# A change to a kernel

A Trainium2 kernel in raw Bass. Each change is traced through the code before it is run; then its result is given, and at the end why.

## The inputs

From the reference program:

~~~python
kernel_name = 'mk_conv_preact_d4_conv_nchw8_r2_9cd7cc'
~~~

The reference program's inputs, by name, type and shape:

~~~text
x: float32 [16, 8, 256, 256]
L1_conv_ln_gamma: float32 [128]
L1_conv_ln_beta: float32 [128]
L1_conv_in_proj_w: float32 [512, 128]
L1_conv_conv_w: float32 [256, 1, 4]
L1_conv_conv_b: float32 [256]
L1_conv_x_proj_w: float32 [72, 256]
L1_conv_dt_proj_w: float32 [256, 8]
L1_conv_dt_proj_b: float32 [256]
L1_conv_A_log: float32 [256, 32]
L1_conv_D: float32 [256]
L1_conv_out_proj_w: float32 [128, 256]
L2_conv_weight: float32 [8, 8, 3, 3]
L2_conv_bias: float32 [8]
L3_conv_weight: float32 [8, 8, 3, 3]
L3_conv_bias: float32 [8]
~~~

## The kernel

This version passes the check below. Parts that the changes do not touch are left out, as marked.

~~~python
from contextlib import ExitStack
import concourse.bass as bass
from concourse import mybir
F32 = mybir.dt.float32
BF16 = mybir.dt.bfloat16
ALU = mybir.AluOpType
ACT = mybir.ActivationFunctionType
P = 128
B, C, H, W = 16, 8, 256, 256
R = 4
TH, TW = H // R, W // R
L = TH * TW
BAND = H // (P // C)
NB = H // BAND
BANDS = BAND // R
T = 512
NC = L // T
TROWS = T // TW
CB = T // W
DI = 256
NH = DI // P
S = 32
DTR = 8
TAPS = 4
PAD = TAPS - 1
XR = 2 * S + DTR
ER = 2 * 3 * C
BORDER = -2.0
EPS = 1e-5
RING = 2
# ... lines 31 to 82 stand in the diff
    with ExitStack() as ctx:
        def sb(name, shape, dt=F32):
            return ctx.enter_context(nc.sbuf_tensor(name, shape, dt))
        def ps(name, shape):
            return ctx.enter_context(nc.psum_tensor(name, shape, F32))
        def sem(name):
            return ctx.enter_context(nc.semaphore(name))
        center_m = sb("center_m", [P, P])
        mean_m = sb("mean_m", [P, P])
        ident = sb("ident", [P, P])
        group_m = sb("group_m", [P, P])
        group_z = sb("group_z", [P, P])
        halo_keep = sb("halo_keep", [P, 4])
        select = sb("select", [3 * S, S * P], BF16)
        w_x = sb("w_x", [P, TAPS, DI])
        w_z = sb("w_z", [P, DI])
        w_xp = sb("w_xp", [P, NH, XR])
        w_dt = sb("w_dt", [2 * S + DTR, DI])
        w_out = sb("w_out", [P, NH, P])
        conv_bias = sb("conv_bias", [P, NH])
        dt_bias = sb("dt_bias", [P, NH])
# ... lines 104 to 107 left out
        w_main = [sb(f"w_main{n}", [P, 3, P]) for n in range(2)]
        w_edge = [sb(f"w_edge{n}", [ER + 1, P]) for n in range(2)]
        eps_col = sb("eps_col", [P, 1])
# ... lines 111 to 113 left out
        x1 = sb("x1", [P, L])
        z = sb("z", [P, L])
        padded = sb("padded", [P, NB + 2, W + 2])
        edge = sb("edge", [2 * S, 2, T])
        stats = sb("stats", [P, 4, NC, 6])
        mv = sb("mv", [P, 4, 2])
        g_mean = sb("g_mean", [P, 4])
        g_dev = sb("g_dev", [P, 4])
        g_var = sb("g_var", [P, 4])
        g_log = sb("g_log", [P, 4])
# ... lines 124 to 127 left out
        g1 = sb("g1", [P, T])
        x2 = sb("x2", [P, 2, T])
        u_ln = sb("u_ln", [P, PAD + T])
        cen = sb("cen", [P, T])
        sq = sb("sq", [P, T])
        rstd = sb("rstd", [P, T])
        xz = sb("xz", [P, 2, NH, T])
        xc = sb("xc", [P, 2, NH, T])
        zs = sb("zs", [P, 2, NH, T])
        dt = sb("dt", [P, 2, NH, T])
        dtx = sb("dtx", [P, 2, NH, T])
        rest = sq[0:2 * S, :]
        parts = sb("parts", [2 * S, 3, T], BF16)
        dt_rows = cen
        b_parts = sb("b_parts", [3 * S, 2, T], BF16)
        c_parts = sb("c_parts", [3 * S, 2, T], BF16)
# ... lines 144 to 155 stand in the diff
        select_in = sem("select_in")
# ... lines 157 to 164 stand in the diff
        x1_in = sem("x1_patch_in")
        st = sem("group_stats")
        gs = sem("group_norm_steps")
        ga = sem("group_rstd")
        g1_done = sem("g1_done")
        base_done = sem("x1_plus_g1")
        x2_out = sem("x2_chunk_out")
# ... lines 172 to 179 left out
        silu_done = sem("silu_done")
        hi_done = sem("part_hi")
# ... lines 182 to 188 left out
        b_cast = sem("b_broadcast")
        c_cast = sem("c_broadcast")
        u_made = sem("state_input")
        a_made = sem("decay")
        c_copied = sem("c_copied")
        h_done = sem("h_done")
        kept = sem("carry_kept")
        hc_done = sem("hc_done")
        summed = sem("y_summed")
        skip_done = sem("y_plus_skip")
# ... lines 199 to 209 stand in the diff
            if name in ("raw_first", "x1_first"):
                return ("raw_first", "x1_first").index(name)
            if name in ("z0_last", "z1_last"):
                return 2 + 3 * B + ("z0_last", "z1_last").index(name)
            return b * 3 + 2 + ("joint", "z1", "x1").index(name)
# ... lines 215 to 224 stand in the diff
            at = c * S + s - n
# ... lines 226 to 232 stand in the diff
        def _(sp):
            def load(dst, src):
                sp.dma_start(dst, src).then_inc(weights_in, 16)
# ... lines 236 to 274 left out
            def load_x1(number):
                sp.wait_ge(x1_rows_out, number * (BANDS * 16) + BANDS * 16)
# ... lines 277 to 279 left out
            def move_parts(b, c):
                sp.wait_ge(lo_done, chunk(b, c + 1))
# ... lines 282 to 295 stand in the diff
            def z_source(k):
                return x2_dram.rearrange("t p w -> t (p w)").rearrange("(g l) (m v) -> l m g v", l=BANDS, v=W)[k]
            def load_edge(b, n, k, conv="conv"):
# ... lines 299 to 312 stand in the diff
                        sp.dma_start(out_rows(image, k * R + r), rows).then_inc(stored, 16)
            def out_rows(image, r):
                return out[bass.ds(image, 1)].rearrange("o c (g r) w -> r (o c) g w", r=BAND)[r]
            sp.wait_ge(setup_p, SETUP_P)
            sp.wait_ge(setup_v, SETUP_V)
# ... lines 318 to 325 left out
            sp.sem_inc(stored, BAND * 16)
            with sp.Fori(0, B) as b:
                image_ahead, image_behind = sp.snap((b + 1) % B), sp.snap((b + (B - 1)) % B)
                for c in range(NC):
                    for s in range(S):
# ... lines 331 to 340 stand in the diff
                        if (c, s) == X1_LOAD:
                            sp.wait_ge(base_done, chunk(b, NC - 1))
                            load_x1(b + 1)
                        for n in range(2):
                            if (c, s) == PADDED_AT[n]:
# ... lines 346 to 357 stand in the diff
                    load_edge(B, n, k, "conv_last")
            store_output(B, B - 1, "conv_last")
            sp.wait_ge(stored, (B + 2) * BAND * 16)
        @block.gpsimd
        def _(pool):
            pool.memset(w_edge[0][:, :], 0.0).then_inc(edge_zero, 1)
            pool.memset(w_edge[1][:, :], 0.0).then_inc(edge_zero, 1)
            pool.memset(raw[:, :, :], 0.0).then_inc(setup_p, 1)
# ... lines 366 to 377 stand in the diff
            pool.tensor_tensor(x2[:, 0], x1[:, 0:T], g1[:, :], ALU.add).then_inc(base_done, 1)
            scale_tokens(0, -1)
# ... lines 380 to 394 left out
        def _(act):
            act.preload_act_table_set(LOG_EXP)
            act.wait_ge(weights_in, N_WEIGHTS * 16)
            act.activation(a_neg[:, :], a_neg[:, :], ACT.Exp).then_inc(setup_a, 1)
            act.wait_ge(select_in, 16)
            act.activation(select[:, :], x1[0:3 * S, :], ACT.Copy).then_inc(setup_a, 1)
# ... lines 401 to 418 stand in the diff
                    act.activation(u_ln[:, 0:PAD], u_ln[:, T:T + PAD], ACT.Copy).then_inc(carry_u, 1)
                else:
                    act.memzero(u_ln[:, 0:PAD]).then_inc(carry_u, 1)
                act.wait_ge(carry_u, chunk(b, c + 1))
                act.wait_ge(scaled, chunk(b, c + 1))
# ... lines 424 to 454 stand in the diff
            def keep(b, c, s):
                act.wait_ge(h_done, state(b, c, s, NH))
                act.activation(carry[:, :, s:s + 1], h[:, s % RING, :, T - 1:T], ACT.Copy).then_inc(kept, 1)
# ... lines 458 to 474 left out
            with act.Fori(0, B) as b:
                for c in range(NC):
                    act.wait_ge(dt_done, chunk(b, c))
# ... lines 478 to 490 stand in the diff
                            centered(b, c)
                        if s == VAR + 1:
                            token_rstd(b, c)
# ... lines 494 to 512 stand in the diff
                                group_rstd(b, name)
            group_rstd(B, "z0_last")
            group_rstd(B, "z1_last")
        @block.tensor
        def _(pe):
            pe.wait_ge(weights_in, N_WEIGHTS * 16)
            pe.wait_ge(setup_v, SETUP_V)
# ... lines 520 to 532 stand in the diff
                group_product(b, name, lambda n: mv[:, n, 0:1])
            def group_var(b, name):
                pe.wait_ge(gs, norm_number(b, name) * GS + 4)
                take_scratch(b, "gn_var", name)
                group_product(b, name, lambda n: g_var[:, n:n + 1])
# ... lines 538 to 613 stand in the diff
                    for s in range(S):
# ... lines 615 to 635 stand in the diff
            def own(ins):
                nonlocal steps
# ... lines 638 to 668 left out
            def group_local(b, name):
                lo, hi = NORMS[name]
                dve.wait_ge(st, norm_number(b, name) + 1)
                dve.memset(spare[:, :], 0.0)
                for n in range(lo, hi):
                    last = dve.bn_aggr(mv[:, n, :], stats[:, n, :, :])
                last.then_inc(gs, 1)
# ... lines 676 to 684 stand in the diff
                dve.wait_ge(gs, at + 3)
                dve.tensor_tensor(g_var[:, lo:hi], g_dev[:, lo:hi], mv[:, lo:hi, 1], ALU.add).then_inc(gs, 1)
            def group_shift(b, name):
                lo, hi = NORMS[name]
# ... lines 689 to 708 left out
            def dilate(number, k, step):
# ... lines 710 to 731 left out
                elif step == 5 + has_halo:
                    ins = dve.tensor_tensor(vmax[:, :, 0:W].rearrange("p r (q w) -> p r q w", q=R),
                                            top.rearrange("p r (w q) -> p r q w", q=R),
                                            raw[:, k * R + 1:(k + 1) * R + 1, :].rearrange("p r (w q) -> p r q w", q=R),
                                            ALU.add)
                else:
                    return
# ... lines 739 to 745 stand in the diff
                normed(Z0 + n, padded[:, 1:NB + 1, 1:W + 1].rearrange("p g (w q) -> p g q w", q=R),
# ... lines 747 to 759 stand in the diff
            def make_u(b, c, s):
                if s == 0:
                    dve.wait_ge(dtx_done, chunk(b, c))
                dve.wait_ge(b_cast, state(b, c, s))
                dve.wait_ge(h_done, state(b, *behind(c, s, RING), NH))
                dve.tensor_tensor(u_in[:, s % RING], dtx[:, c % 2],
                                  b_ps[:, s % 2:s % 2 + 1, :].broadcast_to([P, NH, T]), ALU.mult).then_inc(u_made, 1)
            def scan(b, c, s):
                r = s % RING
                dve.wait_ge(hc_done, state(b, *behind(c, s, RING)))
                if (c or s >= RING) and (c < NC - 1 or s < RING):
                    dve.wait_ge(kept, kept_state(b, *behind(c, s, RING)))
                dve.wait_ge(u_made, state(b, c, s))
# ... lines 773 to 783 stand in the diff
            def softplus_sum(b, c):
                dve.wait_ge(ln_done, chunk(b, c + 1))
                dve.tensor_tensor(dt[:, (c + 1) % 2], xz[:, 0], xz[:, 1], ALU.add).then_inc(dt_done, 1)
            def dt_times_x(b, c):
                dve.wait_ge(dt_done, chunk(b, c + 1))
# ... lines 789 to 811 stand in the diff
            halo_scales(0)
            for k in range(BANDS):
                for step in range(len(DIL_SLOTS)):
                    dilate(0, k, step)
            dve.wait_ge(x1_in, C * 16)
            for k in range(NC):
                last = x1_stats(k)
# ... lines 819 to 830 left out
            with dve.Fori(0, B) as b:
                make_u(b, 0, 0)
                for c in range(NC):
                    for s in range(S):
# ... lines 835 to 851 stand in the diff
                                dve.wait_ge(raw_in, (b + 2) * 3 * 16)
                            raw_stats(s - RAW_STATS[1])
                        if c == Z_STATS[0] and 0 <= s - Z_STATS[1] < NC:
                            if s == Z_STATS[1]:
                                dve.wait_ge(z_in, (b + 1) * BANDS * 16)
                            last = z_stats(Z0, s - Z_STATS[1])
# ... lines 858 to 860 left out
                        if c == X1_STATS[0] and 0 <= s - X1_STATS[1] < NC:
                            if s == X1_STATS[1]:
                                dve.wait_ge(x1_in, (b + 2) * C * 16)
                            last = x1_stats(s - X1_STATS[1])
# ... lines 865 to 874 left out
                        for n in range(2):
                            if PADDED_AT[n] == (c, s):
# ... lines 877 to 891 stand in the diff
            last.then_inc(st, 1)
            for n, name in enumerate(("z0_last", "z1_last")):
                group_local(B, name)
# ... lines 895 to 899 left out
def tables():
# ... lines 901 to 903 left out
    group_z = (in_comb[:, None] == in_comb[None, :]) / 32
# ... lines 905 to 933 left out
    for n, (w, bias) in enumerate(((L2_conv_weight, L2_conv_bias), (L3_conv_weight, L3_conv_bias))):
# ... lines 935 to 953 left out
~~~

## The check

Each version is built for the chip and then run in the instruction-level simulator with its race detector on. The run must end, and the outputs must be finite and agree with the reference within bounds. A version can fail by a data race, a semaphore race, a deadlock, NaN or inf, wrong values, a read of memory that it has not written, or a refusal by the build. The simulator fills memory that was never written with NaN and refuses most reads of bytes that still belong to an earlier tile.

## Change 1, to the kernel above

~~~diff
--- before.py
+++ after.py
@@ -31,52 +31,57 @@
 LAG = 3
 GS = 5
 LOG_EXP = "natural_log_exp_and_others"
-CENTER, VAR, OUT, XPROJ = 0, 2, 4, 19
-X_AT, Z_AT, DT_AT = (6, 9), (12, 14), (22, 24)
-BLOCKS = (16, 26, 29)
+CENTER, VAR, OUT = 0, 2, 4
+X_AT, Z_AT = ((5, 6, 7, 8), (10, 11, 12, 13)), ((15,), (17,))
+XPROJ, DT_AT = (20, 21), ((24,), (26,))
+SKIP, GATE, RESIDUAL, STORE_X2, BASE = OUT - 2, OUT - 1, OUT + 1, OUT + 2, OUT + 5
+SILU = Z_AT[-1][-1] + 2
+SOFTPLUS = DT_AT[-1][-1] + 2
+MOVE_PARTS = XPROJ[-1] + 5
+PLACES = ((14, 16, 18, 19), (22, 23, 25, 27), (29, 31, S + 2, S + 2))
 CONV_AT = {}
 for n, places in enumerate((((1, 0), (1, 1), (1, 2), (2, 0), (2, 1), (2, 2), (3, 0), (3, 1)),
-                            ((4, 1), (4, 2), (5, 0), (5, 1), (5, 2), (6, 0), (7, 0), (7, 1)))):
+                            ((4, 0), (4, 1), (4, 2), (5, 0), (5, 1), (5, 2), (6, 0), (7, 0)))):
     for k, (c, place) in enumerate(places):
-        CONV_AT[n, k] = (c, BLOCKS[place])
-MEAN_AT = {"joint": (0, 26), "z1": (3, 29), "x1": (6, 26)}
-VAR_AT = {"joint": (0, 28), "z1": (4, 16), "x1": (6, 28)}
-DIL_SLOTS = (1, 4, 8, 12, 15, 19, 22)
-PADDED_AT = ((0, 31), (4, 19))
-RAW_STATS, Z_STATS, X1_STATS = (0, 6), (0, 18), (6, 18)
-BASE, X1_LOAD = 8, (6, 9)
+        CONV_AT[n, k] = [c * S + s for s in PLACES[place]]
+MEAN_AT = {"joint": (0, 22), "z1": (3, 30), "x1": (6, 24)}
+VAR_AT = {"joint": (0, 24), "z1": (4, 2), "x1": (6, 26)}
+DIL_SLOTS = (6, 8, 10, 12, 15, 17, 19)
+PADDED_AT = ((0, 27), (4, 5))
+LOAD_Z = (0, STORE_X2 + 1)
+RAW_STATS, Z_STATS, X1_STATS = (0, 6), (0, 14), (6, 16)
+X1_LOAD = (6, BASE + 1)
 RAW, Z0, Z1, X1 = range(4)
 NORMS = {"raw_first": (RAW, RAW + 1), "x1_first": (X1, X1 + 1), "joint": (RAW, Z0 + 1), "z1": (Z1, Z1 + 1),
          "x1": (X1, X1 + 1), "z0_last": (Z0, Z0 + 1), "z1_last": (Z1, Z1 + 1)}
 def tensor_extras(c, s):
-    work = []
-    for name, at in (("center", CENTER), ("var", VAR), ("xproj", XPROJ)):
-        if s == at:
-            work.append((1, (name, c)))
-    if s == OUT and c > 0:
-        work.append((1, ("out", c - 1)))
+    at_state = {("center", c): [CENTER], ("var", c): [VAR], ("out", c): [OUT, OUT], ("xproj", c): XPROJ}
     for half in range(NH):
-        if s in (X_AT[half], X_AT[half] + 1):
-            work.append((s - X_AT[half], ("x", c, half)))
-        if s == Z_AT[half]:
-            work.append((1, ("z", c, half)))
-        if s == DT_AT[half]:
-            work.append((1, ("dt", c, half)))
-    for (n, k), (at_c, at_s) in CONV_AT.items():
-        if at_c == c and s in (at_s, at_s + 1):
-            work.append((s - at_s, ("conv", n, k)))
+        at_state["x", c, half] = X_AT[half]
+        at_state["z", c, half] = Z_AT[half]
+        at_state["dt", c, half] = DT_AT[half]
+    work = [(part, use) for use, states in at_state.items() for part, at in enumerate(states) if at == s]
+    for (n, k), states in CONV_AT.items():
+        work += [(part, ("conv", n, k)) for part, at in enumerate(states) if at == c * S + s]
     for name in MEAN_AT:
         if MEAN_AT[name] == (c, s):
-            work.append((1, ("gn_mean", name)))
+            work.append((0, ("gn_mean", name)))
         if VAR_AT[name] == (c, s):
-            work.append((1, ("gn_var", name)))
+            work.append((0, ("gn_var", name)))
     return work
+def n_parts(use):
+    return {"x": TAPS, "conv": 4, "conv_last": 4, "out": NH, "out_last": NH, "xproj": NH}.get(use[0], 1)
+def bank_of(use):
+    return 0 if use[0] in ("center", "var", "x", "z", "xproj", "dt") else 1
 FIRST_USES = [("gn_mean", "raw_first"), ("gn_var", "raw_first"), ("gn_mean", "x1_first"), ("gn_var", "x1_first"),
               ("center", -1), ("var", -1), ("x", -1, 0), ("x", -1, 1), ("z", -1, 0), ("z", -1, 1), ("xproj", -1),
               ("dt", -1, 0), ("dt", -1, 1)]
-USES = [use for c in range(NC) for s in range(S) for part, use in tensor_extras(c, s) if part] + [("out", NC - 1)]
-LAST_USES = ([("gn_mean", "z0_last"), ("gn_var", "z0_last")] + [("conv_last", 0, k) for k in range(NC)]
+BODY_USES = [use for c in range(NC) for s in range(S) for part, use in tensor_extras(c, s)
+             if part == n_parts(use) - 1]
+LAST_USES = ([("out_last", 0), ("gn_mean", "z0_last"), ("gn_var", "z0_last")] + [("conv_last", 0, k) for k in range(NC)]
              + [("gn_mean", "z1_last"), ("gn_var", "z1_last")] + [("conv_last", 1, k) for k in range(NC)])
+BY_BANK = [[[use for use in uses if bank_of(use) == bank] for uses in (FIRST_USES, BODY_USES, LAST_USES)]
+           for bank in range(2)]
 def build(nc, x, scan_w, conv_w, const, out):
     x1_dram = nc.dram_tensor("x1_dram", (C, TH, R, R, TW), F32, kind="Internal").ap()
     x2_dram = nc.dram_tensor("x2_dram", (TH, P, TW), F32, kind="Internal").ap()
@@ -144,12 +149,13 @@
         u_in = sb("u_in", [P, RING, NH, T])
         h = sb("h", [P, RING, NH, T])
         hc = sb("hc", [P, RING, NH, T])
+        a = sb("a", [P, RING, NH, T])
         c_sb = sb("c_sb", [P, RING, T])
         carry = sb("carry", [P, NH, S])
-        scratch = ps("scratch", [P, T])
+        proj_ps = ps("proj_ps", [P, T])
+        side_ps = ps("side_ps", [P, T])
         b_ps = ps("b_ps", [P, 2, T])
-        c_ps = ps("c_ps", [P, T])
-        a_ps = ps("a_ps", [P, NH, T])
+        c_ps = ps("c_ps", [P, 2, T])
         y_ps = ps("y_ps", [P, NH, T])
         weights_in = sem("weights_in")
         edge_zero = sem("edge_weights_zero")
@@ -157,8 +163,10 @@
         setup_v = sem("setup_v")
         setup_a = sem("setup_a")
         setup_p = sem("setup_p")
-        filled = sem("scratch_filled")
-        emptied = sem("scratch_emptied")
+        proj_filled = sem("proj_ps_filled")
+        proj_emptied = sem("proj_ps_emptied")
+        side_filled = sem("side_ps_filled")
+        side_emptied = sem("side_ps_emptied")
         raw_in = sem("raw_in")
         dil = sem("dilation_steps")
         x1_rows_out = sem("x1_rows_out")
@@ -199,11 +207,12 @@
         gated = sem("y_gated")
         block = ctx.enter_context(nc.Block())
         def used(b, *use):
-            if use in FIRST_USES:
-                return FIRST_USES.index(use) + 1
-            if use in LAST_USES:
-                return len(FIRST_USES) + B * len(USES) + LAST_USES.index(use) + 1
-            return b * len(USES) + len(FIRST_USES) + USES.index(use) + 1
+            first, body, last = BY_BANK[bank_of(use)]
+            if use in first:
+                return first.index(use) + 1
+            if use in last:
+                return len(first) + B * len(body) + last.index(use) + 1
+            return b * len(body) + len(first) + body.index(use) + 1
         def read(b, *use):
             return used(b, *use) + 1
         def norm_number(b, name):
@@ -215,10 +224,10 @@
         def chunk(b, c, n=1):
             return (b * NC + (c + 1)) * n
         def state(b, c, s, n=1):
-            return (b * (NC * S) + (c * S + s + 1 + RING)) * n
+            return (b * (NC * S) + (c * S + s + 1 + LAG)) * n
         def start_ahead(engine, *semaphores, n=1):
             for semaphore in semaphores:
-                engine.sem_inc(semaphore, RING * n)
+                engine.sem_inc(semaphore, LAG * n)
         def kept_state(b, c, s):
             return b * ((NC - 1) * S) + (c * S + s + 1)
         def behind(c, s, n):
@@ -226,7 +235,7 @@
             return at // S, at % S
         N_WEIGHTS = 33
         SETUP_V = 4 + TAPS + 2 * (9 + 6)
-        SETUP_P = 4
+        SETUP_P = 8
         DIL_AT = [4 + 6 * (k + 1) + 1 + (k == BANDS - 1) for k in range(BANDS)]
         DIL = DIL_AT[-1]
         @block.sync
@@ -282,14 +291,16 @@
                 for k in range(3):
                     for rows, to in ((slice(0, S), b_parts), (slice(S, 2 * S), c_parts)):
                         sp.dma_start(to[k * S:(k + 1) * S, (c + 1) % 2, :], parts[rows, k, :]).then_inc(parts_in, 16)
-            def store_x2(b, c):
-                sp.wait_ge(emptied, read(b, "out", c))
-                if c == 0:
+            def store_x2(b, use):
+                c = use[1]
+                sp.wait_ge(side_emptied, read(b, *use))
+                if c == 1:
                     sp.wait_ge(z_in, b * (BANDS * 16) + BANDS * 16)
-                sp.dma_start(x2_dram[c * TROWS:(c + 1) * TROWS].rearrange("t p w -> p t w"),
-                             x2[:, c % 2].rearrange("p (t w) -> p t w", w=TW)).then_inc(x2_out, 16)
+                at = (c - 1) % NC
+                sp.dma_start(x2_dram[at * TROWS:(at + 1) * TROWS].rearrange("t p w -> p t w"),
+                             x2[:, (c + 1) % 2].rearrange("p (t w) -> p t w", w=TW)).then_inc(x2_out, 16)
             def load_z(b):
-                sp.wait_ge(x2_out, b * (NC * 16) + 16)
+                sp.wait_ge(x2_out, chunk(b, 0, 16) + 16)
                 for k in range(BANDS):
                     sp.dma_start(z[k * C * R:(k + 1) * C * R, :].rearrange("p (g w) -> p g w", g=NB),
                                  z_source(k)).then_inc(z_in, 16)
@@ -299,14 +310,14 @@
                 if k < 2:
                     sp.wait_ge(padded_done, b * 2 + n + 1)
                 else:
-                    sp.wait_ge(filled, used(b, conv, n, k - 2))
+                    sp.wait_ge(side_filled, used(b, conv, n, k - 2))
                 for dw in range(3):
                     sp.dma_start(edge[dw * C:(dw + 1) * C, k % 2, :].rearrange("p (g w) -> p g w", w=W),
                                  padded[P - C * R + R - 1:P:R, CB * k:CB * (k + 1), dw:dw + W]).then_inc(edge_in[k % 2], 16)
                     sp.dma_start(edge[(3 + dw) * C:(4 + dw) * C, k % 2, :].rearrange("p (g w) -> p g w", w=W),
                                  padded[0:C * R:R, CB * k + 2:CB * (k + 1) + 2, dw:dw + W]).then_inc(edge_in[k % 2], 16)
             def store_output(b, image, conv="conv"):
-                sp.wait_ge(emptied, read(b, conv, 1, NC - 1))
+                sp.wait_ge(side_emptied, read(b, conv, 1, NC - 1))
                 for k in range(BANDS):
                     for r in range(R):
                         rows = raw[k * C * R + r:(k + 1) * C * R:R, 1:BAND + 1, :]
@@ -331,10 +342,11 @@
                         if (c, s) == (0, 0):
                             sp.wait_ge(stored, b * (BAND * 16) + BAND * 16)
                             load_raw(image_ahead)
+                        if s == STORE_X2:
+                            store_x2(b, ("out", c))
+                        if (c, s) == LOAD_Z:
                             load_z(b)
-                        if s == OUT + 2 and c > 0:
-                            store_x2(b, c - 1)
-                        if s == 24:
+                        if s == MOVE_PARTS:
                             move_parts(b, c)
                         if s == DIL_SLOTS[-1] and 1 <= c <= BANDS:
                             store_x1_rows(b + 1, c - 1)
@@ -346,12 +358,12 @@
                                 load_edge(b, n, 0)
                                 load_edge(b, n, 1)
                             for k in range(2, NC):
-                                if CONV_AT[n, k - 2] == (c, s - 1):
+                                if CONV_AT[n, k - 2][-1] + 1 == c * S + s:
                                     load_edge(b, n, k)
-                        if CONV_AT[1, NC - 1] == (c, s - 2):
+                        if CONV_AT[1, NC - 1][-1] + 2 == c * S + s:
                             store_output(b, image_behind)
-                store_x2(b, NC - 1)
             sp.wait_ge(stored, (B + 1) * BAND * 16)
+            store_x2(B, ("out_last", 0))
             load_z(B)
             for n in range(2):
                 for k in range(NC):
@@ -366,12 +378,14 @@
             pool.memset(padded[:, :, :], 0.0).then_inc(setup_p, 1)
             pool.memset(edge[:, :, :], 1.0).then_inc(setup_p, 1)
             pool.memset(z[:, :], 0.0).then_inc(setup_p, 1)
+            for nothing in (xc[:, 1], zs[:, 1], x2[:, 1, :], hc[:, :, :, :]):
+                pool.memset(nothing, 0.0).then_inc(setup_p, 1)
             def scale_tokens(b, c):
                 pool.wait_ge(rstd_done, chunk(b, c + 1))
                 pool.tensor_tensor(cen[:, :], cen[:, :], rstd[:, :], ALU.mult).then_inc(scaled, 1)
             def make_base(b, c):
                 pool.wait_ge(g1_done, chunk(b, c + 1))
-                pool.wait_ge(x2_out, chunk(b, c, 16))
+                pool.wait_ge(x2_out, chunk(b, c, 16) + 16)
                 at = (c + 1) % NC
                 pool.tensor_tensor(x2[:, at % 2], x1[:, at * T:(at + 1) * T], g1[:, :], ALU.add).then_inc(base_done, 1)
             pool.wait_ge(g1_done, 1)
@@ -401,18 +415,18 @@
             act.wait_ge(setup_v, 1)
             def group_rstd(b, name):
                 lo, hi = NORMS[name]
-                act.wait_ge(filled, used(b, "gn_var", name))
-                act.activation(g_log[:, lo:hi], scratch[:, 0:hi - lo], ACT.Ln, bias=eps_col[:, :]).then_inc(emptied, 1)
-                act.wait_ge(emptied, read(b, "gn_var", name))
+                act.wait_ge(side_filled, used(b, "gn_var", name))
+                act.activation(g_log[:, lo:hi], side_ps[:, 0:hi - lo], ACT.Ln, bias=eps_col[:, :]).then_inc(side_emptied, 1)
+                act.wait_ge(side_emptied, read(b, "gn_var", name))
                 act.activation(g_rstd[:, lo:hi], g_log[:, lo:hi], ACT.Exp, scale=-0.5).then_inc(ga, 1)
             def centered(b, c):
-                act.wait_ge(filled, used(b, "center", c))
-                act.activation(cen[:, :], scratch[:, :], ACT.Copy)
-                act.activation(sq[:, :], scratch[:, :], ACT.Square).then_inc(emptied, 1)
+                act.wait_ge(proj_filled, used(b, "center", c))
+                act.activation(cen[:, :], proj_ps[:, :], ACT.Copy)
+                act.activation(sq[:, :], proj_ps[:, :], ACT.Square).then_inc(proj_emptied, 1)
             def token_rstd(b, c):
-                act.wait_ge(filled, used(b, "var", c))
-                act.activation(rstd[:, :], scratch[:, :], ACT.Ln, bias=eps_col[:, :]).then_inc(emptied, 1)
-                act.wait_ge(emptied, read(b, "var", c))
+                act.wait_ge(proj_filled, used(b, "var", c))
+                act.activation(rstd[:, :], proj_ps[:, :], ACT.Ln, bias=eps_col[:, :]).then_inc(proj_emptied, 1)
+                act.wait_ge(proj_emptied, read(b, "var", c))
                 act.activation(rstd[:, :], rstd[:, :], ACT.Exp, scale=-0.5).then_inc(rstd_done, 1)
             def layer_norm(b, c):
                 if (c + 1) % NC:
@@ -424,31 +438,31 @@
                 act.activation(u_ln[:, PAD:], cen[:, :], ACT.Identity, bias=beta[:, :],
                                scale=gamma[:, :]).then_inc(u_done, 1)
             def copy_x(b, c, half):
-                act.wait_ge(filled, used(b, "x", c, half))
-                act.activation(xz[:, 0, half], scratch[:, :], ACT.Identity,
-                               bias=conv_bias[:, half:half + 1]).then_inc(emptied, 1)
+                act.wait_ge(proj_filled, used(b, "x", c, half))
+                act.activation(xz[:, 0, half], proj_ps[:, :], ACT.Identity,
+                               bias=conv_bias[:, half:half + 1]).then_inc(proj_emptied, 1)
             def copy_z(b, c, half):
-                act.wait_ge(filled, used(b, "z", c, half))
-                act.activation(xz[:, 1, half], scratch[:, :], ACT.Copy).then_inc(emptied, 1)
+                act.wait_ge(proj_filled, used(b, "z", c, half))
+                act.activation(xz[:, 1, half], proj_ps[:, :], ACT.Copy).then_inc(proj_emptied, 1)
             def silus(b, c):
-                act.wait_ge(emptied, read(b, "z", c, NH - 1))
+                act.wait_ge(proj_emptied, read(b, "z", c, NH - 1))
                 act.activation(xc[:, (c + 1) % 2], xz[:, 0], ACT.Silu)
                 act.activation(zs[:, (c + 1) % 2], xz[:, 1], ACT.Silu).then_inc(silu_done, 1)
                 act.preload_act_table_set(LOG_EXP)
             def split_hi(b, c):
-                act.wait_ge(filled, used(b, "xproj", c))
-                act.activation(dt_rows[2 * S:XR, :], scratch[2 * S:XR, :], ACT.Copy)
-                act.activation(parts[:, 0, :], scratch[0:2 * S, :], ACT.Copy).then_inc(hi_done, 1)
+                act.wait_ge(proj_filled, used(b, "xproj", c))
+                act.activation(dt_rows[2 * S:XR, :], proj_ps[2 * S:XR, :], ACT.Copy)
+                act.activation(parts[:, 0, :], proj_ps[0:2 * S, :], ACT.Copy).then_inc(hi_done, 1)
             def split_mid(b, c):
-                act.wait_ge(emptied, read(b, "xproj", c))
+                act.wait_ge(proj_emptied, read(b, "xproj", c))
                 act.activation(parts[:, 1, :], rest[:, :], ACT.Copy).then_inc(mid_done, 1)
             def softplus_in(b, c, half):
-                act.wait_ge(filled, used(b, "dt", c, half))
-                act.activation(xz[:, 0, half], scratch[:, :], ACT.Abs, bias=dt_bias[:, half:half + 1])
-                act.activation(xz[:, 1, half], scratch[:, :], ACT.Relu,
-                               bias=dt_bias[:, half:half + 1]).then_inc(emptied, 1)
+                act.wait_ge(proj_filled, used(b, "dt", c, half))
+                act.activation(xz[:, 0, half], proj_ps[:, :], ACT.Abs, bias=dt_bias[:, half:half + 1])
+                act.activation(xz[:, 1, half], proj_ps[:, :], ACT.Relu,
+                               bias=dt_bias[:, half:half + 1]).then_inc(proj_emptied, 1)
             def softplus_log(b, c):
-                act.wait_ge(emptied, read(b, "dt", c, NH - 1))
+                act.wait_ge(proj_emptied, read(b, "dt", c, NH - 1))
                 act.activation(xz[:, 0], xz[:, 0], ACT.Exp, scale=-1.0).then_inc(exp_done, 1)
                 act.wait_ge(exp_done, chunk(b, c + 1))
                 act.activation(xz[:, 0], xz[:, 0], ACT.Ln, bias=1.0).then_inc(ln_done, 1)
@@ -478,13 +492,13 @@
                     for s in range(S):
                         r = s % RING
                         for half in range(NH):
-                            act.wait_ge(h_done, state(b, *behind(c, s, 1), NH) - (NH - 1 - half))
+                            act.wait_ge(h_done, state(b, *behind(c, s, RING), NH) - (NH - 1 - half))
                             at = half * S + s
-                            act.activation(a_ps[:, half], dt[:, c % 2, half], ACT.Exp,
+                            act.activation(a[:, r, half], dt[:, c % 2, half], ACT.Exp,
                                            scale=a_neg[:, at:at + 1]).then_inc(a_made, 1)
                         act.wait_ge(c_cast, state(b, c, s))
                         act.wait_ge(hc_done, state(b, *behind(c, s, RING)))
-                        act.activation(c_sb[:, r], c_ps[:, :], ACT.Copy).then_inc(c_copied, 1)
+                        act.activation(c_sb[:, r], c_ps[:, s % 2], ACT.Copy).then_inc(c_copied, 1)
                         if (c or s) and (c < NC - 1 or s == 0):
                             keep(b, *behind(c, s, 1))
                         if s == CENTER + 1:
@@ -494,19 +508,19 @@
                         if s == VAR + 2:
                             layer_norm(b, c)
                         for half in range(NH):
-                            if s == X_AT[half] + 2:
+                            if s == X_AT[half][-1] + 1:
                                 copy_x(b, c, half)
-                            if s == Z_AT[half] + 1:
+                            if s == Z_AT[half][-1] + 1:
                                 copy_z(b, c, half)
-                            if s == DT_AT[half] + 1:
+                            if s == DT_AT[half][-1] + 1:
                                 softplus_in(b, c, half)
-                        if s == Z_AT[-1] + 1:
+                        if s == SILU:
                             silus(b, c)
-                        if s == XPROJ + 1:
+                        if s == XPROJ[-1] + 1:
                             split_hi(b, c)
-                        if s == XPROJ + 3:
+                        if s == XPROJ[-1] + 3:
                             split_mid(b, c)
-                        if s == DT_AT[-1] + 1:
+                        if s == SOFTPLUS:
                             softplus_log(b, c)
                         for name in VAR_AT:
                             if VAR_AT[name] == (c, s - 1):
@@ -520,13 +534,13 @@
             pe.wait_ge(setup_a, 2)
             pe.wait_ge(setup_p, SETUP_P)
             def take_scratch(b, *use):
-                pe.wait_ge(emptied, used(b, *use))
+                pe.wait_ge(proj_emptied if bank_of(use) == 0 else side_emptied, used(b, *use))
             def group_product(b, name, rhs):
                 lo, hi = NORMS[name]
                 for n in range(lo, hi):
-                    mm = pe.matmul(scratch[:, n - lo:n - lo + 1], (group_z if n in (Z0, Z1) else group_m)[:, :],
+                    mm = pe.matmul(side_ps[:, n - lo:n - lo + 1], (group_z if n in (Z0, Z1) else group_m)[:, :],
                                    rhs(n), start=True, stop=True, skip_group_check=True)
-                mm.then_inc(filled, 1)
+                mm.then_inc(side_filled, 1)
             def group_mean(b, name):
                 pe.wait_ge(gs, norm_number(b, name) * GS + 1)
                 take_scratch(b, "gn_mean", name)
@@ -538,76 +552,85 @@
             def center(b, c):
                 pe.wait_ge(g1_done, chunk(b, c + 1))
                 take_scratch(b, "center", c)
-                pe.matmul(scratch[:, :], center_m[:, :], g1[:, :], start=True, stop=True).then_inc(filled, 1)
+                pe.matmul(proj_ps[:, :], center_m[:, :], g1[:, :], start=True, stop=True).then_inc(proj_filled, 1)
             def variance(b, c):
                 take_scratch(b, "var", c)
-                pe.matmul(scratch[:, :], mean_m[:, :], sq[:, :], start=True, stop=True).then_inc(filled, 1)
-            def project_x(b, c, half, part):
-                if part == 0:
+                pe.matmul(proj_ps[:, :], mean_m[:, :], sq[:, :], start=True, stop=True).then_inc(proj_filled, 1)
+            def project_x(b, c, half, tap):
+                if tap == 0:
                     pe.wait_ge(u_done, chunk(b, c + 1))
                     take_scratch(b, "x", c, half)
-                for k in range(part * TAPS // 2, (part + 1) * TAPS // 2):
-                    mm = pe.matmul(scratch[:, :], w_x[:, k, half * P:(half + 1) * P], u_ln[:, k:k + T],
-                                   start=(k == 0), stop=(k == TAPS - 1), skip_group_check=True)
-                if part:
-                    mm.then_inc(filled, 1)
+                mm = pe.matmul(proj_ps[:, :], w_x[:, tap, half * P:(half + 1) * P], u_ln[:, tap:tap + T],
+                               start=(tap == 0), stop=(tap == TAPS - 1), skip_group_check=True)
+                if tap == TAPS - 1:
+                    mm.then_inc(proj_filled, 1)
             def project_z(b, c, half):
                 take_scratch(b, "z", c, half)
-                pe.matmul(scratch[:, :], w_z[:, half * P:(half + 1) * P], u_ln[:, PAD:],
-                          start=True, stop=True).then_inc(filled, 1)
-            def x_proj(b, c):
-                pe.wait_ge(silu_done, chunk(b, c + 1))
-                take_scratch(b, "xproj", c)
-                for half in range(NH):
-                    mm = pe.matmul(scratch[0:XR, :], w_xp[:, half, :], xc[:, (c + 1) % 2, half],
-                                   start=(half == 0), stop=(half == NH - 1))
-                mm.then_inc(filled, 1)
+                pe.matmul(proj_ps[:, :], w_z[:, half * P:(half + 1) * P], u_ln[:, PAD:],
+                          start=True, stop=True).then_inc(proj_filled, 1)
+            def x_proj(b, c, half):
+                if half == 0:
+                    pe.wait_ge(silu_done, chunk(b, c + 1))
+                    take_scratch(b, "xproj", c)
+                mm = pe.matmul(proj_ps[0:XR, :], w_xp[:, half, :], xc[:, (c + 1) % 2, half],
+                               start=(half == 0), stop=(half == NH - 1), skip_group_check=True)
+                if half == NH - 1:
+                    mm.then_inc(proj_filled, 1)
             def dt_proj(b, c, half):
                 pe.wait_ge(hi_done, chunk(b, c + 1))
                 take_scratch(b, "dt", c, half)
-                pe.matmul(scratch[:, :], w_dt[2 * S:XR, half * P:(half + 1) * P], dt_rows[2 * S:XR, :],
-                          start=True, stop=True).then_inc(filled, 1)
-            def out_proj(b, c):
-                pe.wait_ge(gated, chunk(b, c))
-                take_scratch(b, "out", c)
-                for half in range(NH):
-                    mm = pe.matmul(scratch[:, :], w_out[:, half, :], xc[:, c % 2, half],
-                                   start=(half == 0), stop=(half == NH - 1))
-                mm.then_inc(filled, 1)
+                pe.matmul(proj_ps[:, :], w_dt[2 * S:XR, half * P:(half + 1) * P], dt_rows[2 * S:XR, :],
+                          start=True, stop=True).then_inc(proj_filled, 1)
+            def out_proj(b, use, half):
+                c = use[1]
+                if half == 0:
+                    pe.wait_ge(gated, chunk(b, c))
+                    take_scratch(b, *use)
+                mm = pe.matmul(side_ps[:, :], w_out[:, half, :], xc[:, (c + 1) % 2, half],
+                               start=(half == 0), stop=(half == NH - 1), skip_group_check=True)
+                if half == NH - 1:
+                    mm.then_inc(side_filled, 1)
             def sum_states(b, c, s):
                 pe.wait_ge(hc_done, state(b, c, s))
-                if s == 0 and c:
-                    pe.wait_ge(skip_done, chunk(b, c - 1, NH))
                 for half in range(NH):
+                    if s == 0:
+                        pe.wait_ge(skip_done, chunk(b, c, NH) - (NH - 1 - half))
                     mm = pe.matmul(y_ps[:, half], ident[:, :], hc[:, s % RING, half],
                                    start=(s == 0), stop=(s == S - 1), skip_group_check=True)
                 mm.then_inc(summed, 1)
             def convolve(b, use, part):
                 _, n, k = use
-                out_rows = scratch[:, :].rearrange("p (g w) -> p g w", w=W)
                 if part == 0:
                     pe.wait_ge(padded_done, b * 2 + n + 1)
                     take_scratch(b, *use)
-                for dw in ((0, 1), (2,))[part]:
-                    pe.matmul(out_rows, w_main[n][:, dw, :], padded[:, 1 + CB * k:1 + CB * (k + 1), dw:dw + W],
-                              start=(dw == 0), stop=False, skip_group_check=True)
-                if part:
+                if part < 3:
+                    pe.matmul(side_ps[:, :].rearrange("p (g w) -> p g w", w=W), w_main[n][:, part, :],
+                              padded[:, 1 + CB * k:1 + CB * (k + 1), part:part + W],
+                              start=(part == 0), stop=False, skip_group_check=True)
+                else:
                     pe.wait_ge(edge_in[k % 2], b * (NC * 6 * 16) + ((n * NC + k) // 2 + 1) * (6 * 16))
-                    pe.matmul(scratch[:, :], w_edge[n][:, :], edge[0:ER + 1, k % 2, :],
-                              start=False, stop=True, skip_group_check=True).then_inc(filled, 1)
+                    pe.matmul(side_ps[:, :], w_edge[n][:, :], edge[0:ER + 1, k % 2, :],
+                              start=False, stop=True, skip_group_check=True).then_inc(side_filled, 1)
             def extra(b, part, use):
                 name, *at = use
-                if name == "conv":
+                if name in ("conv", "conv_last"):
                     convolve(b, use, part)
+                elif name in ("out", "out_last"):
+                    out_proj(b, use, part)
                 elif name == "x":
                     project_x(b, *at, part)
+                elif name == "xproj":
+                    x_proj(b, *at, part)
                 else:
-                    {"center": center, "var": variance, "z": project_z, "xproj": x_proj, "dt": dt_proj,
-                     "out": out_proj, "gn_mean": group_mean, "gn_var": group_var}[name](b, *at)
+                    {"center": center, "var": variance, "z": project_z, "dt": dt_proj,
+                     "gn_mean": group_mean, "gn_var": group_var}[name](b, *at)
+            for half in range(NH):
+                mm = pe.matmul(y_ps[:, half], ident[:, :], hc[:, 0, half], start=True, stop=False,
+                               skip_group_check=True)
             for use in FIRST_USES:
-                for part in ((0, 1) if use[0] == "x" else (1,)):
+                for part in range(n_parts(use)):
                     extra(0, part, use)
-            start_ahead(pe, b_cast, c_cast, summed)
+            start_ahead(pe, b_cast, c_cast)
             with pe.Fori(0, B) as b:
                 for c in range(NC):
                     pe.wait_ge(parts_in, chunk(b, c, 6 * 16))
@@ -615,21 +638,16 @@
                         sel = select[:, s * P:(s + 1) * P]
                         pe.wait_ge(u_made, state(b, *behind(c, s, 2)))
                         pe.matmul(b_ps[:, s % 2], sel, b_parts[:, c % 2, :], start=True, stop=True).then_inc(b_cast, 1)
-                        pe.wait_ge(c_copied, state(b, *behind(c, s, 1)))
-                        pe.matmul(c_ps[:, :], sel, c_parts[:, c % 2, :], start=True, stop=True).then_inc(c_cast, 1)
-                        if c or s >= LAG:
-                            sum_states(b, *behind(c, s, LAG))
+                        pe.wait_ge(c_copied, state(b, *behind(c, s, 2)))
+                        pe.matmul(c_ps[:, s % 2], sel, c_parts[:, c % 2, :], start=True, stop=True).then_inc(c_cast, 1)
+                        sum_states(b, *behind(c, s, LAG))
                         for part, use in tensor_extras(c, s):
                             extra(b, part, use)
-                for s in range(S - LAG, S):
-                    sum_states(b, NC - 1, s)
-                out_proj(b, NC - 1)
+            for s in range(LAG):
+                sum_states(B, *behind(0, s, LAG))
             for use in LAST_USES:
-                if use[0] == "conv_last":
-                    convolve(B, use, 0)
-                    convolve(B, use, 1)
-                else:
-                    extra(B, 1, use)
+                for part in range(n_parts(use)):
+                    extra(B, part, use)
         @block.vector
         def _(dve):
             steps = 0
@@ -676,9 +694,9 @@
             def group_deviation(b, name):
                 lo, hi = NORMS[name]
                 at = norm_number(b, name) * GS
-                dve.wait_ge(filled, used(b, "gn_mean", name))
-                dve.tensor_copy(g_mean[:, lo:hi], scratch[:, 0:hi - lo]).then_inc(emptied, 1)
-                dve.wait_ge(emptied, read(b, "gn_mean", name))
+                dve.wait_ge(side_filled, used(b, "gn_mean", name))
+                dve.tensor_copy(g_mean[:, lo:hi], side_ps[:, 0:hi - lo]).then_inc(side_emptied, 1)
+                dve.wait_ge(side_emptied, read(b, "gn_mean", name))
                 dve.tensor_tensor(g_dev[:, lo:hi], mv[:, lo:hi, 0], g_mean[:, lo:hi], ALU.subtract).then_inc(gs, 1)
                 dve.wait_ge(gs, at + 2)
                 dve.tensor_tensor(g_dev[:, lo:hi], g_dev[:, lo:hi], g_dev[:, lo:hi], ALU.mult).then_inc(gs, 1)
@@ -739,7 +757,7 @@
                 dilation_step(number, at, ins)
             def make_g1(b, c):
                 at = (c + 2) % NC
-                dve.wait_ge(filled, used(b, "center", c))
+                dve.wait_ge(proj_filled, used(b, "center", c))
                 dve.wait_ge(base_done, chunk(b, c + 1))
                 normed(X1, g1[:, :], x1[:, at * T:(at + 1) * T]).then_inc(g1_done, 1)
             def pad(b, n):
@@ -747,13 +765,13 @@
                        z[:, :].rearrange("p (g q w) -> p g q w", g=NB, q=R)).then_inc(padded_done, 1)
             def add_conv(b, use):
                 _, n, k = use
-                dve.wait_ge(filled, used(b, *use))
+                dve.wait_ge(side_filled, used(b, *use))
                 block_z = z[:, k * T:(k + 1) * T].rearrange("p (g q w) -> p g q w", g=CB, q=R)
                 block_o = raw[:, 1 + CB * k:1 + CB * (k + 1), :].rearrange("p g (w q) -> p g q w", q=R)
-                dve.tensor_tensor(block_o if n else block_z, scratch[:, :].rearrange("p (g w q) -> p g q w", g=CB, q=R),
-                                  block_z, ALU.add).then_inc(emptied, 1)
+                dve.tensor_tensor(block_o if n else block_z, side_ps[:, :].rearrange("p (g w q) -> p g q w", g=CB, q=R),
+                                  block_z, ALU.add).then_inc(side_emptied, 1)
                 if n == 0:
-                    dve.wait_ge(emptied, read(b, *use))
+                    dve.wait_ge(side_emptied, read(b, *use))
                     last = z_stats(Z1, k)
                     if k == NC - 1:
                         last.then_inc(st, 1)
@@ -773,11 +791,11 @@
                 for half in range(NH):
                     dve.wait_ge(a_made, state(b, c, s, NH) - (NH - 1 - half))
                     start = carry[:, half, s:s + 1] if c else 0.0
-                    dve.tensor_tensor_scan(h[:, r, half], a_ps[:, half], u_in[:, r, half], start,
+                    dve.tensor_tensor_scan(h[:, r, half], a[:, r, half], u_in[:, r, half], start,
                                            ALU.mult, ALU.add).then_inc(h_done, 1)
             def split_rest(b, c):
                 dve.wait_ge(hi_done, chunk(b, c + 1))
-                dve.tensor_tensor(rest[:, :], scratch[0:2 * S, :], parts[:, 0, :], ALU.subtract).then_inc(emptied, 1)
+                dve.tensor_tensor(rest[:, :], proj_ps[0:2 * S, :], parts[:, 0, :], ALU.subtract).then_inc(proj_emptied, 1)
             def split_lo(b, c):
                 dve.wait_ge(mid_done, chunk(b, c + 1))
                 dve.tensor_tensor(parts[:, 2, :], rest[:, :], parts[:, 1, :], ALU.subtract).then_inc(lo_done, 1)
@@ -789,23 +807,27 @@
                 dve.wait_ge(silu_done, chunk(b, c + 1))
                 at = (c + 1) % 2
                 dve.tensor_tensor(dtx[:, at], dt[:, at], xc[:, at], ALU.mult).then_inc(dtx_done, 1)
-            def gate(b, c):
-                dve.wait_ge(summed, state(b, c, S - 1))
+            def add_skip(b, c):
                 for half in range(NH):
-                    dve.scalar_tensor_tensor(out=xc[:, c % 2, half], in0=xc[:, c % 2, half],
+                    dve.wait_ge(summed, state(b, *behind(c, 0, 1)))
+                    dve.scalar_tensor_tensor(out=xc[:, (c + 1) % 2, half], in0=xc[:, (c + 1) % 2, half],
                                              scalar=d_skip[:, half:half + 1], in1=y_ps[:, half],
                                              op0=ALU.mult, op1=ALU.add).then_inc(skip_done, 1)
+            def gate(b, c):
                 dve.wait_ge(skip_done, chunk(b, c, NH))
-                dve.tensor_tensor(xc[:, c % 2], xc[:, c % 2], zs[:, c % 2], ALU.mult).then_inc(gated, 1)
-            def residual(b, c):
-                dve.wait_ge(filled, used(b, "out", c))
-                dve.wait_ge(base_done, chunk(b, c))
-                dve.tensor_tensor(x2[:, c % 2], x2[:, c % 2], scratch[:, :], ALU.add).then_inc(emptied, 1)
+                dve.tensor_tensor(xc[:, (c + 1) % 2], xc[:, (c + 1) % 2], zs[:, (c + 1) % 2],
+                                  ALU.mult).then_inc(gated, 1)
+            def residual(b, use):
+                c = use[1]
+                dve.wait_ge(side_filled, used(b, *use))
+                dve.tensor_tensor(x2[:, (c + 1) % 2], x2[:, (c + 1) % 2], side_ps[:, :],
+                                  ALU.add).then_inc(side_emptied, 1)
             dve.wait_ge(raw_in, 3 * 16)
             for k in range(NC):
                 last = raw_stats(k)
             last.then_inc(st, 1)
-            dve.sem_inc(emptied, 1)
+            dve.sem_inc(proj_emptied, 1)
+            dve.sem_inc(side_emptied, 1)
             group_local(0, "raw_first")
             group_deviation(0, "raw_first")
             group_shift(0, "raw_first")
@@ -835,17 +857,19 @@
                         if s + 1 < S or c + 1 < NC:
                             make_u(b, *behind(c, s, -1))
                         scan(b, c, s)
-                        if s == OUT - 2 and c > 0:
-                            gate(b, c - 1)
-                        if s == OUT + 1 and c > 0:
-                            residual(b, c - 1)
-                        if s == XPROJ + 2:
+                        if s == SKIP:
+                            add_skip(b, c)
+                        if s == GATE:
+                            gate(b, c)
+                        if s == RESIDUAL:
+                            residual(b, ("out", c))
+                        if s == XPROJ[-1] + 2:
                             split_rest(b, c)
-                        if s == XPROJ + 4:
+                        if s == XPROJ[-1] + 4:
                             split_lo(b, c)
-                        if s == DT_AT[-1] + 2:
+                        if s == SOFTPLUS + 1:
                             softplus_sum(b, c)
-                        if s == DT_AT[-1] + 3:
+                        if s == SOFTPLUS + 2:
                             dt_times_x(b, c)
                         if c == RAW_STATS[0] and 0 <= s - RAW_STATS[1] < NC:
                             if s == RAW_STATS[1]:
@@ -877,15 +901,16 @@
                                 pad(b, n)
                         if 1 <= c <= BANDS and s in DIL_SLOTS:
                             dilate(b + 1, c - 1, DIL_SLOTS.index(s))
-                        for (n, k), (at_c, at_s) in CONV_AT.items():
-                            if (at_c, at_s + 2) == (c, s):
+                        for (n, k), states in CONV_AT.items():
+                            if states[-1] + 1 == c * S + s:
                                 add_conv(b, ("conv", n, k))
                                 if (n, k) == (0, NC - 1):
                                     group_local(b, "z1")
                         if s == S - 1:
                             make_g1(b, c)
-                gate(b, NC - 1)
-                residual(b, NC - 1)
+            add_skip(B, 0)
+            gate(B, 0)
+            residual(B, ("out_last", 0))
             dve.wait_ge(z_in, (B + 1) * BANDS * 16)
             for k in range(NC):
                 last = z_stats(Z0, k)
~~~

### Trace

1. Hunks in order.
 - Constants: the schedule slots are moved, CONV_AT becomes lists of four states, and uses are split by bank.
 - Buffers: new SBUF `a` [P,2,2,512] F32, 8 KiB per partition. PSUM becomes proj_ps, side_ps, b_ps x2, c_ps x2, y_ps x2.
 - Semaphores: `filled`/`emptied` split into proj and side pairs. `state()` is offset by LAG=3, and SETUP_P goes from 4 to 8.
 - sync: store_x2 moves to state OUT+2 of every chunk, load_z to (0,7).
 - pool: four more memsets, and make_base waits one more store.
 - act: exponentials go to `a`, and c_ps is double buffered.
 - pe: one matmul per part, sum_states rolls over the loop edge, and a pre-loop matmul into y_ps is added.
 - dve: add_skip, gate and residual roll over the loop edge.

2. PSUM space. The tiles use 1+1+2+2+2 = 8 banks of 2 KiB, exactly the eight the Trainium skill gives in its PSUM page. Before: 1+2+1+2+2 = 8. NC = 4096/512 = 8, BAND = 16, NB = 16, BANDS = 4, CB = 2.

3. SBUF space. z and x1 take 16 KiB each, raw about 16 to 18 KiB, padded 18*258*4 = 18576 bytes, select 8 KiB. xz, xc, zs, dt, dtx, u_in, h, hc and a take 8 KiB each, 72 KiB in all. Weights take 4 KiB for w_x plus several KiB, the small T tiles about 2 KiB each, x2 and c_sb 4 KiB each. Some declarations are left out, so the total cannot be formed; the growth is 8 KiB.

4. Bank uses. Bank 0 FIRST: center, var, x, x, z, z, xproj, dt, dt. In the body, order at one chunk is center 0, var 2, x half 0 ending at 8, x half 1 at 13, z at 15 and 17, xproj at 21, dt at 24 and 26. Each part range is disjoint: 5–8, 10–13, 20–21. Readers on act: center read at 1, var at 3, x at 9 and 14, z at 16 and 18, xproj at 22 (hi) and 23 (rest), dt at 25 and 27. Each precedes the next fill except z half 0 read at 16 before fill at 17, which also precedes.

5. Bank 1 interleaving: can two groups be open at once? OUT takes both parts at state 4. PLACES[0] = 14,16,18,19; [1] = 22,23,25,27; [2] = 29,31,34,34, where 34 is state 2 of the next chunk. joint at (0,22),(0,24); z1 mean at (3,30), var at (4,2); x1 at (6,24),(6,26). CONV n=0 uses chunk 1 places 0,1,2; chunk 2 places 0,1,2; chunk 3 places 0,1, ending at (3,27). z1 mean (3,30) lies after it. CONV n=1 uses (4,0),(4,1),(4,2),(5,0..2),(6,0),(7,0); it starts at (4,14), after var at (4,2). Chunk 6 only has 14–19, and x1 at 24 and 26 is clear. No group overlaps another, and the last part of place 2 at state 2 precedes OUT at 4.

6. Order of `body.index` against the order of issue at (c, 2) with parts 2 and 3 both at 34: enumerate gives part 2, then 3, both inside chunk c+1. The use is counted at part 3, `n_parts(use)-1`. "out" has `[OUT, OUT]`, so parts 0 then 1. Good. ("gn_mean" part 0 = 1-1.) Reader order on the side bank: add_conv at states[-1]+1, i.e. 20, 28 and 35 (state 3); residual at 5; joint mean after 22. Each waits its own count, and each fill waits `used`, so the chain is strict.

7. Does `used` count fills correctly? side_emptied starts at 1 by sem_inc, and used for the first use is 1, so the wait is met. After its matmul filled = 1 and the reader waits 1. The body adds b*len(body). `read` = used+1. Consistent with two increments chains: xproj emptied by split_rest only, dt by Relu only. Centered's Copy before Square is on the same engine, in order, with only Square incrementing. cen readers wait rstd_done, which follows both.

8. State offset. state(0,0,0) = 4, and behind(c,s,n) yields s - n, so state of -3 is 1, of -1 is 3. start_ahead now increments by LAG. `b_cast` and `c_cast` are started by pe at 3: make_u(b,0,0) waits state 4, met after one matmul. hc_done, h_done, u_made, a_made and c_copied need 3 ahead too; their start_ahead calls sit in left-out lines, through the changed helper. summed lost its start: which increments supply it? The first trips of sum_states run behind(0,0,3) = (-1,29), three calls in the states before chunk 0, and each increments once, giving 1, 2, 3. So summed reaches 3 after s=2, and at (0,3) it becomes 4 = state(0,0,0).

9. sum_states(b,-1,29): waits hc_done >= state = 1; hc_done starts at 3, so it passes. `s == 0` is false with s=29,30,31, start=False, stop at 31. Its slot is s % RING with zeroed hc. The bank was opened by the pre-loop matmul with start=True from hc zero, so y_ps = 0. In a later image, chunk -1 is the real chunk 7 of the previous one. How does the y slot ring hold: hc is RING=2 deep while the sum lags three states?

10. That lag is tested. hc for state s+2 overwrites slot s; its writer must wait summed for s. pe sums s at its step s+3, after b_cast of s+3, which needs u_made(s+1), and c_cast of s+3, which needs c_copied(s+1). u_made(s+1) and c_copied(s+1) need h_done(s-1) and hc_done(s-1). Nothing there needs hc(s+2), so no cycle. The same LAG held before.

11. skip_done: at s=0, wait >= chunk(b,c,2)-(1-half). chunk(0,0,2) = 2; half 0 waits 1, half 1 waits 2. add_skip at c=0 of b=0 increments twice. dve at (0,0,SKIP=2) waits summed >= state(behind(0,0,1)) = 3, met by the three dummy sums issued at states 0,1,2. sum of (0,0) runs at pe state 3. No cycle: the third dummy needs b matmul for s=2, i.e. u_made(0), already behind. dve at state 2 has issued make_u for s=3, which needs b_cast(3) — `make_u(b, *behind(c, s, -1))` precedes scan(2). pe at 3 casts b before its sum, so its b_cast and c_cast do come first; b_cast(3) needs u_made(1), and pe step 2 with its dummy sum lies earlier. Closes.

12. add_skip indices. At c, `xc[:, (c+1)%2]` is chunk c-1's buffer; for c=0 it is index 1, memset to zero by pool together with zs[:,1] and x2[:,1]. Before the loop silus(0,-1) writes index 0. The next silus(b,c) writes (c+1)%2 at state 19, after out_proj read xc at state 4: act waits z's emptied, whose fill on pe comes after the out matmul; the matmuls complete in order. Readers dtx: silu at c overwrites chunk c-1's xc after add_skip, and gate, both before gated. zs is read by gate before gated, as well. Are the pool memsets ordered before these first uses? pe and sync wait setup_p 8; act and dve wait lines: silus(0,-1) writes index 0 only, and dve's first use follows summed, which pe issues after SETUP_P.

13. hc first real write by its engine follows c_copied, which follows c_cast by pe after SETUP_P: ordered. But the race detector's view of x2: pool writes x2[:,1] memset itself; residual at c=0 waits side_filled of ("out",0), from pe after setup_p.

14. residual no longer waits base_done. For c, x2[(c+1)%2] is base of c-1, made by make_base(b,c-2), at BASE=9 of chunk c-2. make_g1(b,c-2) at state 31 waits base_done chunk(b,c-1) on dve itself. make_base(b,c-2) increments base_done to chunk(b,c-1), since the first add gives 1 = chunk(0,-1+1)... chunk(0,0)=1, and make_base(0,0) gives 2 = chunk(0,1), matching make_g1(0,0)'s wait of 2. So residual at c=2 follows; at c=1, base 0 is awaited at make_g1 of the preload.

15. make_base waits x2_out >= chunk(b,c,16)+16. At (0,0) that is 32, in units of 16: two stores. It writes x2[1]. Stores: store_x2(0,("out",0)) at state 6 gives 16 only; the second is in chunk 1. Does the prologue add to x2_out? chunk(b,c,16)=16 previously met with no store at (0,0), so a 16 start lies in the unseen lines. With it, the c=0 store gives 32, and the base at state 9 passes. load_z waits chunk(b,0,16)+16 = 32 at (0,7): consistent with that start of 16, c=0 being the previous image's chunk 7.

16. store_x2 `c == 1` waits z_in for b's load_z before overwriting x2_dram row 0; at c=0 row block 7 is written, and z_in of load b-1 was consumed long before. z_in is awaited at (0,14) by Z_STATS; load at 7. pad at (0,27) after normed joint: mean 22, deviation, var 24, act rstd at 25. The edge load for pad follows at sync. Z's previous readers: add_conv(1,7) ends (7,20), before load at next (0,7), and store_output waits its emptied first on sync: closed. Stats of z0..7 at 14..21, mean at 22: dve group_local after the last stats at 21. RAW_STATS 6..13 is done first.

17. Deadlock around sync order: store_output at (7,19+2=21) waits add_conv at 20. x1 stats at (6,16..23), mean 24; X1_LOAD at (6,10) waits base_done chunk(b,7) = made at (6,9). move_parts at 26 waits split_lo at 25. DIL rows at DIL_SLOTS[-1]=19. PADDED_AT[1]=(4,5): z1 var at (4,2), rstd act at 3, shift unseen; pad at 5 with convolve at 14. Sync at (4,5) waits padded there, then (4,6) store. No reversed pair.

18. softplus: SOFTPLUS = 28 on act, sum at 29, dt×x at 30, make_u of the next chunk at 31 waits dtx_done. `a` slot: act's write to a[r] waits h_done two back, whose scan was its reader. The RING keep(s-1) wait h_done follows. carry: the scan of chunk c+1 at s reads carry; kept before. c_ps[s%2]: pe waits c_copied two back, and b_ps likewise by u_made. c_sb[r] waits hc_done two back.

19. Forecast. The riskiest new access is the rolled-over `y_ps`/`xc` tail at c=0, closed by the `skip_done` and `summed` counts and the memsets under SETUP_P=8. Unseen semaphore starts remain, in particular hc_done and x2_out, and no printed line breaks. A pass is the forecast.

Verdict before the run: it passes the check (chance of passing: 70 in 100).

### Result

The version passed the check.

## Why change 1 passed

A near version failed with a data race:

~~~text
RaceCondition: Single-core race (core 0)
WRITE(hc) without proper synchronization with prior op READ(hc) which is PE instruction #30, but this WRITE is only synchronized with PE instructions through #28.
Prior Instruction I-7289 :  PE Matmult wait:S[hc_done]>=R[PE_tmp_7262] out=[dt.float32@y_ps_set:[[1024, 128], [1, 512]]] in=[dt.float32@hc_set:[[2048, 128], [1, 512]], dt.float32@ident_set:[[128, 128], [1, 128]]] start_tensor_calc=False stop_tensor_calc=False tile_size=(128, 128) tile_position=(0, 0) 
[cut]
~~~

From that version to this one:

~~~diff
--- before.py
+++ after.py
@@ -631,5 +631,5 @@
                 for part in range(n_parts(use)):
                     extra(0, part, use)
-            start_ahead(pe, b_cast, c_cast, summed)
+            start_ahead(pe, b_cast, c_cast)
             with pe.Fori(0, B) as b:
                 for c in range(NC):
~~~

The place most easily broken was the count of `summed`. `sum_states` now runs in every state, so its first three calls, `behind(0, 0, 3)` to `behind(0, 2, 3)`, name states 29 to 31 of chunk -1. Each ends in `mm.then_inc(summed, 1)`. These calls supply the three head-start counts that `state()` adds as `LAG`: 1, 2, 3. The sum of state (0,0) then makes 4, which is `state(0,0,0)`.

The line that keeps it right is `start_ahead(pe, b_cast, c_cast)`, without `summed`. The near version still named it, so `summed` ran three ahead of the sums done. A wait for a given sum was met three sums early.

Its message fits: a WRITE(hc) was ordered only through PE instruction #28, while the matmul #30, waiting on `hc_done` and writing `y_ps`, still read `hc`. The writer of `hc` and its wait are not printed; it likely waits on `summed` two states back, since `hc` has `RING = 2` slots. `add_skip`, whose wait for 3 is printed, would likewise have been let through at once; no run shows that.

The rule comes from the code and the message: increments made in advance must match exactly the head start that `state()` adds to the waits. The passing simulator run settles nothing about the chip.

The trace in hindsight. The forecast was right. Step 8 decided it: it asked which increments replace the lost start of `summed` and counted 1, 2, 3, then 4 at (0,3). Step 11 carried that to `add_skip`.

Step 5 is false in "Chunk 6 only has 14–19". `CONV_AT[1, 5]` is (5, 2), so its parts 2 and 3 fall at S + 2, state 2 of chunk 6. The groups still do not overlap. Step 4 lists the read at 23 among the readers on act, but `split_rest` runs on dve; its place in the order is unchanged.

Steps 10 and 13 rested on the unprinted writer of `hc`, steps 8 and 9 on an unseen start of `hc_done`, step 15 on an unseen start of `x2_out`, and step 3 on a guessed size of `raw`. The pass settles those doubts for the simulator.

To carry over. When a drained tail is rolled over a loop edge so that dummy first trips also increment a semaphore, recount its head start: the dummies and any separate advance increment must together match exactly the head start that the waits add, not each supply the whole of it.
